# A change to a kernel

A Trainium2 kernel in raw Bass. Each change is traced through the code before it is run; then its result is given, and at the end why.

## The inputs

From the reference program:

~~~python
kernel_name = 'mk_decoder_preln_d4_seqx_r8_9ecb3f'
~~~

The reference program's inputs, by name, type and shape:

~~~text
x: float32 [32, 128, 128]
ctx_768: float32 [32, 120, 96]
mask_BxS2_bk0: bool [32, 120]
mask_BxS_bf1: bool [32, 128]
mask_BxS2_bf1: bool [32, 120]
L0_attn_in_proj: float32 [128, 64]
L0_attn_out_proj: float32 [64, 128]
L0_attn_frequencies: float32 [64]
L0_attn_decays: float32 [64]
L0_attn_ss_W: float32 [128, 128]
L0_attn_ss_b: float32 [128]
L0_attn_gate_W: float32 [128, 128]
L0_attn_gate_b: float32 [128]
L0_attn_fin_W: float32 [128, 128]
L0_attn_fin_b: float32 [128]
L0_xattn_Wq: float32 [128, 128]
L0_xattn_bq: float32 [128]
L0_xattn_Wk: float32 [96, 128]
L0_xattn_bk: float32 [128]
L0_xattn_Wv: float32 [96, 128]
L0_xattn_bv: float32 [128]
L0_xattn_Wo: float32 [128, 128]
L0_xattn_bo: float32 [128]
L0_xattn_ln_gamma: float32 [128]
L0_xattn_ln_beta: float32 [128]
L0_ffn_router_w: float32 [8, 128]
L0_ffn_w_gate: float32 [8, 128, 512]
L0_ffn_w_up: float32 [8, 128, 512]
L0_ffn_w_down: float32 [8, 512, 128]
L1_attn_Wproj: float32 [128, 384]
L1_attn_bproj: float32 [384]
L1_attn_W0: float32 [8, 8]
L1_attn_ln_g: float32 [8]
L1_attn_ln_b: float32 [8]
L1_attn_gn_g: float32 [128]
L1_attn_gn_b: float32 [128]
L1_attn_Wout: float32 [128, 128]
L1_attn_bout: float32 [128]
L1_xattn_ln_x_g: float32 [96]
L1_xattn_ln_x_b: float32 [96]
L1_xattn_ln_l_g: float32 [128]
L1_xattn_ln_l_b: float32 [128]
L1_xattn_qn_g: float32 [64]
L1_xattn_kn_g: float32 [64]
L1_xattn_Wq: float32 [128, 128]
L1_xattn_Wkv: float32 [256, 96]
L1_xattn_Wlkv: float32 [256, 128]
L1_xattn_Wo: float32 [128, 128]
L1_xattn_bo: float32 [128]
L1_ffn_gate_w: float32 [64, 128]
L1_ffn_gate_b: float32 [64]
L1_ffn_w1: float32 [64, 88, 128]
L1_ffn_w2: float32 [64, 128, 88]
L1_ffn_w3: float32 [64, 88, 128]
L1_ffn_ws1: float32 [176, 128]
L1_ffn_ws2: float32 [128, 176]
L1_ffn_ws3: float32 [176, 128]
L2_attn_W_qkv: float32 [384, 128]
L2_attn_W_out: float32 [128, 128]
L2_attn_b_out: float32 [128]
L2_xattn_Wq: float32 [128, 128]
L2_xattn_Wk: float32 [96, 128]
L2_xattn_Wv: float32 [96, 128]
L2_xattn_W_film_in: float32 [128, 256]
L2_xattn_b_film_in: float32 [256]
L2_xattn_W_film_out: float32 [128, 256]
L2_xattn_b_film_out: float32 [256]
L2_xattn_g_norm_in: float32 [128]
L2_xattn_b_norm_in: float32 [128]
L2_xattn_g_norm_out: float32 [128]
L2_xattn_b_norm_out: float32 [128]
L2_xattn_g_ffn: float32 [128]
L2_xattn_b_ffn: float32 [128]
L2_xattn_W1: float32 [128, 512]
L2_xattn_b1: float32 [512]
L2_xattn_W2: float32 [512, 128]
L2_xattn_b2: float32 [128]
L2_xattn_log_dt: float32 [128]
L2_xattn_A_re: float32 [128, 64]
L2_xattn_A_im: float32 [128, 64]
L2_xattn_C_re: float32 [128, 64]
L2_xattn_C_im: float32 [128, 64]
L2_xattn_D_skip: float32 [128]
L2_xattn_mod_gate: float32 []
L2_ffn_router_w: float32 [8, 128]
L2_ffn_actor_w1: float32 [50, 128]
L2_ffn_actor_b1: float32 [50]
L2_ffn_actor_w2: float32 [6, 50]
L2_ffn_actor_b2: float32 [6]
L2_ffn_gate_w: float32 [8, 336, 128]
L2_ffn_up_w: float32 [8, 336, 128]
L2_ffn_down_w: float32 [8, 128, 336]
L3_attn_gamma: float32 [128]
L3_attn_w_qkv: float32 [128, 3072]
L3_attn_w_out: float32 [1024, 128]
L3_xattn_q_w: float32 [128, 128]
L3_xattn_q_b: float32 [128]
L3_xattn_kv_w: float32 [96, 256]
L3_xattn_kv_b: float32 [256]
L3_xattn_proj_w: float32 [128, 128]
L3_xattn_proj_b: float32 [128]
L3_ffn_W_up: float32 [512, 128]
L3_ffn_W_down: float32 [128, 512]
L3_ffn_W_q: float32 [512, 128]
L3_ffn_keys: float32 [4, 64, 2, 64]
L3_ffn_down_embed: float32 [512, 128]
L3_ffn_up_embed: float32 [512, 128]
~~~

## The kernel

This version passes the check below. Parts that the changes do not touch are left out, as marked.

~~~python
from collections import namedtuple
from contextlib import ExitStack, contextmanager
import numpy as np
import concourse.bass as bass
from concourse import mybir
F32 = mybir.dt.float32
BF16 = mybir.dt.bfloat16
I32 = mybir.dt.int32
U8 = mybir.dt.uint8
U32 = mybir.dt.uint32
ALU = mybir.AluOpType
ACT = mybir.ActivationFunctionType
AX = mybir.AxisListType
NB, S, D = 32, 128, 128
SC, DC = 120, 96
P = 128
EPS = 1e-5
DMA = 16
# ... lines 19 to 33 left out
def phase(nc, label, names):
    with ExitStack() as ctx:
# ... lines 36 to 40 left out
        def sb(name, shape, dt=F32):
            return ctx.enter_context(nc.sbuf_tensor(f"{label}_{name}", shape, dt))
        def ps(name, shape, dt=F32):
            return ctx.enter_context(nc.psum_tensor(f"{label}_{name}", shape, dt))
        yield s, sb, ps
        nums = sorted(x.num for x in s)
# ... lines 47 to 61 stand in the diff
def row_stats(R, dve, i, chain):
    chain(dve.bn_stats(R.bn[:, 0], row(R.x, i)))
    chain(dve.bn_aggr(R.aggr[:, 0], R.bn[:, 0]))
    return dve.tensor_copy(row(R.stats, i), R.aggr[:, 0])
# ... lines 66 to 92 left out
U = 2
# ... lines 94 to 97 left out
PER = 4
def skewed(eng, depth, n=NB, per=PER):
    head = -(-depth // per) * per
    loops = (n - head) // per
    def fixed(t):
        return lambda lag: [(t - lag, (t - lag) % per)] if 0 <= t - lag < n else []
    def running(i, k):
        return lambda lag: [(i * per + (head + k - lag), (k - lag) % per)]
    for t in range(head):
        yield fixed(t)
    with eng.Fori(0, loops) as i:
        for k in range(per):
            yield running(i, k)
    for t in range(head + loops * per, n + depth):
        yield fixed(t)
def halved(eng, depth, n=2 * NB, per=PER):
    head = -(-depth // per) * per
    loops = (n - head) // per
    def fixed(t):
        return lambda lag: [((t - lag) // 2, (t - lag) % 2, t - lag, (t - lag) % per)] if 0 <= t - lag < n else []
    def running(i, k):
        return lambda lag: [(i * (per // 2) + (head + k - lag) // 2, (k - lag) % 2, i * per + (head + k - lag), (k - lag) % per)]
    for t in range(head):
        yield fixed(t)
    with eng.Fori(0, loops) as i:
        for k in range(per):
            yield running(i, k)
    for t in range(head + loops * per, n + depth):
        yield fixed(t)
def written_out(depth, n=NB, per=PER):
    def fixed(t):
        return lambda lag: [(t - lag, (t - lag) % per)] if 0 <= t - lag < n else []
    for t in range(n + depth):
        yield fixed(t)
# ... lines 132 to 151 left out
def turns_removed(dve, chain, arg, n):
    chain(dve.tensor_scalar(n, arg, float(1 / (2 * np.pi)), ROUND, ALU.mult, ALU.add))
    chain(dve.tensor_scalar(n, n, ROUND, None, ALU.subtract))
    for part in TWO_PI:
        chain(dve.scalar_tensor_tensor(out=arg, in0=n, scalar=-part, in1=arg, op0=ALU.mult, op1=ALU.add))
# ... lines 157 to 164 stand in the diff
        for u, b, n in held(i):
# ... lines 166 to 290 left out
def l0_attn(nc, R, A):
    NS, GROUP = 64, 32
    kernel_rows = nc.dram_tensor("kernel_rows", (P, 2 * S), F32, kind="Internal").ap()
    with phase(nc, "l0_attn", SSM + "var_ready rstd_ready shift_ready w_in vchain decay_ready phase_ready trig_ready envelope_ready "
# ... lines 295 to 314 left out
        with nc.Block() as block:
            @block.sync
            def _(sp):
# ... lines 318 to 327 left out
                sp.dma_start(R.ssm_rows, M.kpad[:]).then_inc(s.rows_out, DMA)
# ... lines 329 to 335 stand in the diff
                        pool.wait_ge(s.xhat_ready, n)
                        pool.tensor_copy(yrow[:, u], pair(y, b)).then_inc(s.y_ready, 1)
# ... lines 338 to 343 stand in the diff
# ... lines 344 to 347 left out
                dve.wait_ge(s.trig_ready, 2)
# ... lines 349 to 355 stand in the diff
                with dve.Fori(0, NB) as i:
                    normalised(R, dve, i, row(xall, i)).then_inc(s.all_normal, 1)
                ssm_tables(dve, chain, s, M)
                with dve.Fori(0, COARSE) as i:
# ... lines 360 to 436 left out
def l0_xattn(nc, R, A):
    H, HD, SUB = 16, 8, 4
    SCALE = HD ** -0.5
    with phase(nc, "l0_xattn", "var_ready rstd_ready shift_ready w_in ones_set vchain pchain xhat_ready ctx_ready xT_psum xT_ready "
# ... lines 441 to 443 left out
        wq, wo, wkv = sb("wq", [P, P]), sb("wo", [P, P]), sb("wkv", [DC + 1, 256])
# ... lines 445 to 447 left out
        kTm, va, ksq = sb("kTm", [P, PER, SUB, SC]), sb("va", [P, PER, H, 32]), sb("ksq", [P, P])
# ... lines 449 to 452 left out
        empty = sb("empty", [P, BLOCKS0 // CLEAR0, D + 2])
        p_s, p_a, p_c, p_av, p_r = ps("p_s", [P, 4, SUB * P]), ps("p_a", [P, 512]), ps("p_c", [P, 512]), ps("p_av", [P, SUB, P]), ps("p_r", [P, SUB, P])
        with nc.Block() as block:
            @block.sync
            def _(sp):
# ... lines 458 to 464 left out
                for c in range(CLEAR0):
                    sp.dma_start(R.slots0.rearrange("(p a) d -> p a d", p=P)[:, c * rows:(c + 1) * rows], empty[:]).then_inc(s.cleared, DMA)
                sp.wait_ge(s.cleared, CLEAR0 * DMA)
# ... lines 468 to 483 stand in the diff
                        pool.wait_ge(s.squares_k, b + 1)
# ... lines 485 to 490 left out
                    for b, u in item(4):
                        pool.wait_ge(s.lnvar_ready, b + 1)
                        chain(pool.tensor_tensor(ln[:, u % 2, 2:3], ln[:, u % 2, 1:2], eps[:], ALU.add))
                        pool.tensor_tensor(ln[:, u % 2, 3:4], ln[:, u % 2, 2:3], R.minus_half[:, 0:1], ALU.pow).then_inc(s.lnrstd_ready, 1)
# ... lines 495 to 507 stand in the diff
                        dve.wait_ge(s.rows_psum, b + 1)
                        av = p_r[:].rearrange("p m (j e) -> p m j e", j=4)
                        chain(dve.reciprocal(rden[:].rearrange("p (m j) -> p m j", m=SUB), av[:, :, :, HD]))
                        dve.tensor_tensor(heads[:, u % 2].rearrange("p (j m e) -> p m j e", m=SUB, j=4), av[:, :, :, 0:HD],
                                          rden[:].rearrange("p (m j) -> p m j", m=SUB).unsqueeze(3).broadcast_to((P, SUB, 4, HD)),
                                          ALU.mult).then_inc(s.heads_ready, 1)
                    for b, u in item(1):
                        dve.wait_ge(s.kT_psum, b + 1)
                        dve.tensor_tensor(kTm[:, u], p_c[:, 0:SC].unsqueeze(1).broadcast_to((P, SUB, SC)),
                                          head4[:].unsqueeze(2).broadcast_to((P, SUB, SC)), ALU.mult).then_inc(s.kT_ready, 1)
# ... lines 518 to 631 left out
def l0_route(nc, R, A, tab):
    E, REGION = 8, NB * P
    with phase(nc, "l0_route", "var_ready rstd_ready shift_ready w_in vchain xhat_ready xT_psum xT_ready logits_psum top_ready picks_ready "
# ... lines 635 to 642 left out
        past, which, gone = sb("past", [P, TILES0, E]), sb("which", [P, TILES0]), sb("gone", [P, TILES0])
        p_a, p_b = ps("p_a", [P, 512]), ps("p_b", [P, 512])
        with nc.Block() as block:
            @block.sync
            def _(sp):
                load(sp, A, s.w_in, [(router, "L0_ffn_router_w"), (lower, "c_before"), (dest, "c_dest2"), (first, "c_first"),
# ... lines 649 to 655 stand in the diff
# ... lines 656 to 660 left out
# ... lines 661 to 673 stand in the diff
# ... lines 674 to 682 left out
                        dve.tensor_tensor(x2[:, u, 1, D + 1:D + 2], d[:, u % 2], x2[:, u, 0, D + 1:D + 2], ALU.mult).then_inc(s.slot_ready, 1)
# ... lines 684 to 743 left out
        x, w, to, part = sb("x", [P, V, D + 2]), sb("w", [P, V, 2 * F * P]), sb("to", [P, V, 1], U32), sb("part", [P, V, 1])
        xT, sg, h, y, table = sb("xT", [P, 2, P]), sb("sg", [P, 2, F * P]), sb("h", [P, 2, F * P]), sb("y", [P, V, P]), sb("table", [P, 1])
        p_x, p_g, p_u, p_y = ps("p_x", [P, 512]), ps("p_g", [P, 2, 512]), ps("p_u", [P, 2, 512]), ps("p_y", [P, 512])
        x_in, w_in = [s.x0, s.x1, s.x2, s.x3], [s.w0, s.w1, s.w2, s.w3]
# ... lines 748 to 823 left out
def l0_combine(nc, R, A, ys):
    K, V = 2, 4
# ... lines 826 to 868 left out
def l1_attn(nc, R, A):
    H, HD = 16, 8
    W = 2 * P
    PAIRS = NB // 2
    with phase(nc, "l1_attn", "var_ready rstd_ready shift_ready w_in blocks_ready composed vchain xhat_ready xT_psum xT_ready proj_psum proj_read "
# ... lines 874 to 901 left out
        with nc.Block() as block:
            @block.sync
            def _(sp):
# ... lines 905 to 908 left out
# ... lines 909 to 915 stand in the diff
                        after(pool, s.out_taken, b)
                        pool.tensor_tensor(side(xb[:]), pair(R.x, b), both(bout), ALU.add).then_inc(s.xb_ready, 1)
# ... lines 918 to 924 stand in the diff
# ... lines 925 to 928 left out
                chain(dve.tensor_tensor(bproj[:, W:3 * P], bproj[:, W:3 * P], lnb[:], ALU.subtract))
# ... lines 930 to 932 left out
                dve.wait_ge(s.composed, 1)
# ... lines 934 to 969 left out
                for item in skewed(dve, 3, PAIRS):
# ... lines 971 to 1011 left out
                    for b, u in item(2):
                        dve.wait_ge(s.sqmean_psum, b + 1)
                        dve.tensor_scalar(st3[:, 0], p_m[:, 2 * H:4 * H], 1.0 / (HD * S), EPS, ALU.mult, ALU.add).then_inc(s.gnvar_ready, 1)
# ... lines 1015 to 1023 left out
# ... lines 1024 to 1030 stand in the diff
                                                  scale=R.rstd[:, bass.ds(b * 2 + r, 1)], bias=R.shift[:, bass.ds(b * 2 + r, 1)])
# ... lines 1032 to 1139 left out
def l1_xattn(nc, R, A, xb, ys, xTall):
    H, HD, K = 2, 64, P + SC
    N, TOP, CAP, FAR, CLEAR = 64, 6, 64, 8192, 4
    SLOTS, WIDE = N * CAP, D + 2
    with phase(nc, "l1_xattn", "var_ready rstd_ready var2_ready rstd2_ready w_in set_ready gammas_ready vchain pchain ctxvar_ready ctxrstd_ready z_ready "
# ... lines 1145 to 1151 stand in the diff
        ctxt, m4, mneg, onesb = sb("ctxt", [SC, NB, DC]), sb("m4", [1, NB, SC // 4], U32), sb("mneg", [1, NB, SC], BF16), sb("onesb", [1, P], BF16)
# ... lines 1153 to 1155 left out
        ssq, rms = sb("ssq", [P, PER, 7]), sb("rms", [P, PER, 7])
        vl, vc = sb("vl", [P, PER, H, HD + 1]), sb("vc", [SC, PER, H, HD + 1])
        qT, kT = sb("qT", [P, P]), sb("kT", [P, K])
        nm, nb, E, eT = sb("nm", [P, H]), sb("nb", [P, H]), sb("E", [P, H, K]), sb("eT", [P, 4, P])
# ... lines 1160 to 1162 left out
        empty, zero = sb("empty", [P, SLOTS // P // CLEAR, WIDE]), sb("zero", [P, 1024])
# ... lines 1164 to 1170 left out
        with nc.Block() as block:
            @block.sync
# ... lines 1173 to 1181 stand in the diff
                    sp.dma_start(xb.rearrange("(p a) d -> p a d", p=P)[:, c * rows:(c + 1) * rows], empty[:]).then_inc(s.cleared, DMA)
                parts = NB * P * TOP * D // P // 1024
                for c in range(parts):
                    sp.dma_start(ys.rearrange("(p a) d -> p (a d)", p=P)[:, c * 1024:(c + 1) * 1024], zero[:]).then_inc(s.filled, DMA)
                sp.wait_ge(s.filled, parts * DMA)
# ... lines 1187 to 1199 stand in the diff
                        if old:
                            pool.wait_ge(s.own_ready, old[0][0] + 1)
                        p = pool.tensor_tensor(rms[:, u], ssq[:, u], R.minus_half[:, 0:7], ALU.pow)
                        p.then_inc(s.rms_ready, 1)
                    for b, u in old:
                        if not item(2):
                            pool.wait_ge(s.own_ready, b + 1)
                            w = (u + 3) % PER
                            pool.tensor_tensor(rms[:, w, 6:7], ssq[:, w, 6:7], R.minus_half[:, 0:1], ALU.pow).then_inc(s.rms_ready, 1)
                    for b, u in item(0):
                        if u == 0:
                            pool.wait_ge(s.ctxvar_ready, b + PER)
                            chain(pool.tensor_tensor(st[:, :, 2], st[:, :, 1], eps[0:SC], ALU.add))
                            pool.tensor_tensor(st[:, :, 3], st[:, :, 2], R.minus_half[0:SC, 0:PER], ALU.pow).then_inc(s.ctxrstd_ready, PER)
                    for b, u in item(7):
                        pool.wait_ge(s.slot_ready, b + 1)
# ... lines 1216 to 1220 left out
                    pool.wait_ge(R.scattered[u], NB // PER * TOP * DMA)
# ... lines 1222 to 1231 stand in the diff
                chain(dve.memset(onesP[:], 1.0))
# ... lines 1233 to 1253 stand in the diff
                            for r in range(PER):
# ... lines 1255 to 1259 left out
                    for b, u in item(2):
# ... lines 1261 to 1263 left out
                        dve.tensor_scalar(ssq[:, u, 0:6], ssq[:, u, 0:6], 1.0 / HD, 1e-16, ALU.mult, ALU.max).then_inc(s.ssq_ready, 1)
# ... lines 1265 to 1309 left out
                    for b, u in item(4):
# ... lines 1311 to 1313 left out
                        chain(dve.bn_aggr(R.aggr[:, u], R.bn[:, u]))
# ... lines 1315 to 1321 stand in the diff
                    for b, u in item(7):
# ... lines 1323 to 1363 left out
                    for b, u in item(5):
                        act.wait_ge(s.logits_psum, b + 1)
# ... lines 1366 to 1374 stand in the diff
# ... lines 1375 to 1442 left out
        **{n: np.ascontiguousarray(np.tile(a[n], 2).reshape(P, 1)) for n in ("L1_xattn_qn_g", "L1_xattn_kn_g")},
# ... lines 1444 to 1502 left out
    chain(dve.scalar_tensor_tensor(out=wre[:], in0=er[:], scalar=2.0, in1=q[:], op0=ALU.mult, op1=ALU.mult))
    chain(dve.scalar_tensor_tensor(out=wim[:], in0=ei[:], scalar=2.0, in1=q[:], op0=ALU.mult, op1=ALU.mult))
# ... lines 1505 to 1538 left out
def l1_ffn(nc, R, A):
    E, K, CAP = 64, 6, 64
# ... lines 1541 to 1552 left out
        to, part = sb("to", [P, V, 1], U32), sb("part", [P, V, 1])
# ... lines 1554 to 1629 left out
def l1_out(nc, R, A, ys, xTall):
    K, V, FC, FP, SPLIT, eps = 6, 4, 2, 88, 3, 1e-6
    PAIRS, W, M = NB // 2, 2 * P, P + 1
# ... lines 1633 to 1819 left out
def l2_film(nc, R, A, toep, xin, film, M):
    H, TOP, HD = 4, 32, 32
    with phase(nc, "l2_film", "toeplitz_in mix_in var_ready rstd_ready shift_ready var2_ready rstd2_ready turned_psum scales_ready w_in vchain set_ready ctx_ready xhat_ready xT_psum xT_ready "
                   "kqv_psum kqv_ready scores_psum sc_ready max_ready exp_ready top_ready z_ready masked rz_ready diag_ready mT_psum mT_ready "
                   "c_psum c_ready film_psum xin_done film_done") as (s, sb, ps):
        wq, wkv, wf, bf, gate = sb("wq", [P, P]), sb("wkv", [DC, 256]), sb("wf", [P, 512]), sb("bf", [P, 512]), sb("gate", [P, 1])
# ... lines 1826 to 1828 left out
        m4, mneg, onesb = sb("m4", [1, NB, SC // 4], U32), sb("mneg", [1, NB, SC], BF16), sb("onesb", [1, P], BF16)
        tm4, tm = sb("tm4", [P, NB // 4], U32), sb("tm", [P, NB])
# ... lines 1831 to 1834 left out
        top, nm, e_t, z, rz = sb("top", [P, H, TOP]), sb("nm", [P, H]), sb("e_t", [P, H, TOP]), sb("z", [P, H]), sb("rz", [P, H])
# ... lines 1836 to 1839 left out
        with nc.Block() as block:
            @block.sync
            def _(sp):
                load(sp, A, s.w_in, [(wq, "L2_xattn_Wq"), (wkv, "L2_xattn_Wkv"), (wf, "L2_xattn_W_film"), (bf, "L2_xattn_b_film"),
                                     (gate, "L2_xattn_mod_gate"), (gam, "L2_xattn_g_norm_in"), (bet, "L2_xattn_b_norm_in"),
                                     (m4, "mask_BxS2_bf1"), (tm4, "mask_BxS_bf1"), (turn, "c_turn")])
# ... lines 1846 to 1849 left out
# ... lines 1850 to 1879 stand in the diff
# ... lines 1880 to 1938 left out
            def _(act):
                def diagonals(h):
# ... lines 1941 to 1947 stand in the diff
                            last = act.activation(e_t[:, h], top[:, h], ACT.Exp, bias=nm[:, h:h + 1], accum_out=z[:, h:h + 1])
                        last.then_inc(s.z_ready, 1)
                    for b, u in item(0):
                        after(act, s.xin_done, b - 3)
                        act.activation(xhat[:, u], row(R.x, b), ACT.Identity, scale=R.rstd[:, bass.ds(b, 1)],
                                       bias=R.shift[:, bass.ds(b, 1)]).then_inc(s.xhat_ready, 1)
# ... lines 1954 to 2036 left out
def l2_mix(nc, R, A, toep, xin, film, M):
    GROUP, FC, PAIRS = 32, 4, NB // 2
# ... lines 2039 to 2183 left out
def l2_ffn(nc, R, A):
    E, AH, K, I = 8, 50, 6, 336
# ... lines 2186 to 2190 left out
    with phase(nc, "l2_ffn", FLIP + "max_ready exps_ready ah_psum ah_ready+2 al_psum+2 al_ready+2 experts_in shares_ready turned_psum turned_ready rows_out "
# ... lines 2192 to 2205 left out
        with nc.Block() as block:
            @block.sync
            def _(sp):
# ... lines 2209 to 2216 left out
                for g in range(NG):
                    for c in range(CH):
                        after(sp, s.share_used, g * CH + c + 1 - RING)
                        for e, lo, hi in owners(c):
# ... lines 2221 to 2227 stand in the diff
                def added(b, v):
# ... lines 2229 to 2236 left out
                    for q in range(G):
# ... lines 2238 to 2244 stand in the diff
                        dve.wait_ge(s.al_psum, n + U)
                        dve.tensor_copy(row(al, b), p_o[:, u, 0:K]).then_inc(s.al_ready, 1)
                dve.wait_ge(s.al_ready, NB + U)
# ... lines 2248 to 2253 left out
                dve.tensor_tensor(tmp[:], L[:], wide(m1), ALU.subtract).then_inc(s.max_ready, 1)
# ... lines 2255 to 2368 left out
def l3_attn(nc, R, A):
    HD, NH, HALF = 64, 16, 8
    HC = HALF * HD // P
    with phase(nc, "l3_attn", "var_ready rstd_ready shift_ready w_in vchain squares_ready rms_ready mask_ready xhat_ready xT_psum xT_ready v_psum v_ready "
# ... lines 2373 to 2376 left out
        xhat, xT, ssq = sb("xhat", [P, 2, P]), sb("xT", [P, 2, P]), sb("ssq", [P, NB])
        qT, kT, v = sb("qT", [P, 2, HC, P]), sb("kT", [P, 2, HC, P]), sb("v", [P, PER, HALF, HD])
        nm, sums, rden = sb("nm", [P, 2, HALF]), sb("sums", [P, 2, HALF]), sb("rden", [P, HALF])
        E, eT, headsT = sb("E", [P, 2, HALF, P]), sb("eT", [P, HALF, P]), sb("headsT", [P, PER, HC, P])
        p_s, p_e, p_x, p_y = ps("p_s", [P, 2, 2, 512]), ps("p_e", [P, HALF, P]), ps("p_x", [P, 512]), ps("p_y", [P, 512])
        with nc.Block() as block:
            @block.sync
            def _(sp):
# ... lines 2385 to 2407 stand in the diff
                        dve.tensor_tensor(E[:, u % 2], E[:, u % 2], rden[:].unsqueeze(2).broadcast_to((P, HALF, P)), ALU.mult).then_inc(s.norm_ready, 1)
                    for b, hf, n, u in item(3):
                        dve.wait_ge(s.scores_psum, n + 1)
                        dve.tensor_reduce(nm[:, u % 2], p_s[:, u % 2].rearrange("p a (h t) -> p (a h) t", t=P), AX.X, ALU.max,
# ... lines 2412 to 2524 left out
def l3_xattn(nc, R, A):
    H, HD, SUB = 16, 8, 4
    with phase(nc, "l3_xattn", "var_ready rstd_ready shift_ready w_in ones_set vchain xhat_ready ctx_ready xT_psum xT_ready kT_psum kT_ready vq_psum qT_ready va_ready "
# ... lines 2528 to 2530 left out
        wq, wo, wkv, bq, bo = sb("wq", [P, P]), sb("wo", [P, P]), sb("wkv", [DC + 1, 256]), sb("bq", [P, 1]), sb("bo", [P, P])
        head4, slot4 = sb("head4", [P, SUB]), sb("slot4", [P, SUB])
        xhat, xT, cT = sb("xhat", [P, 2, P]), sb("xT", [P, P]), sb("cT", [DC + 1, 2, SC])
        qT, kTm, va = sb("qT", [P, 2, P]), sb("kTm", [P, 2, SUB, SC]), sb("va", [P, PER, H, 32])
        pick = sb("pick", [P, SUB, SC])
        nm, nmT, E, oT = sb("nm", [P, P]), sb("nmT", [P, P]), sb("E", [P, 4, SUB * P]), sb("oT", [P, SUB, P])
        rden, heads, headsT, xb = sb("rden", [P, H]), sb("heads", [P, P]), sb("headsT", [P, P]), sb("xb", [P, 2, P])
        p_s, p_a, p_c, p_av, p_r = ps("p_s", [P, 4, SUB * P]), ps("p_a", [P, 512]), ps("p_c", [P, 512]), ps("p_av", [P, SUB, P]), ps("p_r", [P, SUB, P])
        with nc.Block() as block:
            @block.sync
            def _(sp):
                load(sp, A, s.w_in, [(wq, "L3_xattn_q_w"), (wo, "L3_xattn_proj_w"), (bq, "L3_xattn_q_b"), (bo, "L3_xattn_proj_b"),
                                     (head4, "c_head4"), (slot4, "c_slot4")])
                sp.dma_start(wkv[0:DC], A["L3_xattn_kv_w"]).then_inc(s.w_in, DMA)
# ... lines 2545 to 2553 stand in the diff
# ... lines 2554 to 2556 left out
# ... lines 2557 to 2571 stand in the diff
                                          p_s[:, :, 0:SUB * SC].rearrange("p j (m k) -> p j m k", m=SUB), AX.X, ALU.max, negate=True).then_inc(s.max_ready, 1)
# ... lines 2573 to 2577 left out
                    for b, u in item(1):
                        dve.wait_ge(s.kT_psum, b + 1)
                        dve.tensor_tensor(kTm[:, u % 2], p_c[:, 0:SC].unsqueeze(1).broadcast_to((P, SUB, SC)),
                                          head4[:].unsqueeze(2).broadcast_to((P, SUB, SC)), ALU.mult).then_inc(s.kT_ready, 1)
# ... lines 2582 to 2685 left out
def l3_ffn(nc, R, A):
    H, NK, K, NE, HF = 4, 64, 8, 512, 4
    NG_, NC = H * NE, H * 2 * K * K
    W, PAIRS, PER2, PER_W = 2 * P, NB // 2, 2, 4
    with phase(nc, "l3_ffn", "var_ready rstd_ready shift_ready w_in vchain xhat_ready xT_psum xT_ready q_psum q_ready sim_psum sums_ready cut_ready exp_ready "
                   "dot_psum w_ready silu_ready rest_added up_psum h_ready wT_psum wT_ready out_psum out_taken") as (s, sb, ps):
        wq, keys, down = sb("wq", [P, NE]), sb("keys", [P, HF, P]), sb("down", [P, NE])
# ... lines 2693 to 2702 left out
        with nc.Block() as block:
            @block.sync
            def _(sp):
                load(sp, A, s.w_in, [(wq, "L3_ffn_W_q"), (keys, "L3_ffn_keys"), (down, "L3_ffn_down_embed"), (up, "L3_ffn_up_embed"),
# ... lines 2707 to 2717 stand in the diff
                    last = w[:, v, r].rearrange("p (h k) -> p h k", h=H)[:, :, NE - 1]
                    dve.tensor_tensor(last, last, rest[:, u, r * H:(r + 1) * H], ALU.add).then_inc(s.rest_added, 1)
                for item in skewed(dve, 3, PAIRS, PER_W):
# ... lines 2721 to 2771 left out
            def _(act):
# ... lines 2773 to 2783 left out
                def exps(b, v, r):
# ... lines 2785 to 2791 stand in the diff
                                                  scale=R.rstd[:, bass.ds(b * 2 + r, 1)], bias=R.shift[:, bass.ds(b * 2 + r, 1)])
# ... lines 2793 to 2904 left out
        def sb(name, shape, dt=F32):
            return ctx.enter_context(nc.sbuf_tensor(name, shape, dt))
        R = Named()
        R.x = sb("x", [P, NB, D])
        R.stats = sb("stats", [P, NB, 2])
        R.vareps = sb("vareps", [P, NB])
        R.rstd = sb("rstd", [P, NB])
        R.shift = sb("shift", [P, NB])
        R.minus_half = sb("minus_half", [P, NB])
        R.bn = sb("bn", [P, 8, 6])
        R.aggr = sb("aggr", [P, 8, 2])
        R.ident = sb("ident", [P, P])
        R.ones = sb("ones", [P, P])
        R.onesb = sb("onesb", [P, P], BF16)
        R.ctxT = sb("ctxT", [DC + 1, NB, SC])
        R.causal = sb("causal", [P, P])
        R.head8 = sb("head8", [P, 16])
        R.cap = sb("cap", [P, P])
        R.ssm_rows = nc.dram_tensor("ssm_rows", (P, 2 * S), F32, kind="Internal").ap()
        R.share_rows = nc.dram_tensor("share_rows", (8 * NB * P,), F32, kind="Internal").ap()
        R.scattered = [ctx.enter_context(nc.semaphore(f"scattered{u}")) for u in range(PER)]
        R.slots0 = nc.dram_tensor("slots0_in", (BLOCKS0 * P, D + 2), F32, kind="Internal").ap()
        R.sent0 = [ctx.enter_context(nc.semaphore(f"sent0_{u}")) for u in range(4)]
        R.stored0 = [ctx.enter_context(nc.semaphore(f"stored0_{u}")) for u in range(4)]
        R.stored = [ctx.enter_context(nc.semaphore(f"stored{u}")) for u in range(4)]
# ... lines 2930 to 2974 left out
    A = {n: nc.dram_tensor(f"in_{n}", a.shape, mybir.dt.from_np(a.dtype), kind="ExternalInput").ap()
         for n, a in arrays.items()}
# ... lines 2977 to 2980 left out
~~~

## The check

Each version is built for the chip and then run in the instruction-level simulator with its race detector on. The run must end, and the outputs must be finite and agree with the reference within bounds. A version can fail by a data race, a semaphore race, a deadlock, NaN or inf, wrong values, a read of memory that it has not written, or a refusal by the build. The simulator fills memory that was never written with NaN and refuses most reads of bytes that still belong to an earlier tile.

## Change 1, to the kernel above

~~~diff
--- before.py
+++ after.py
@@ -47,15 +47,24 @@
         for n in nums:
             nc.gpsimd.sem_clear(range(n, n + 1))
         nc.all_engine_barrier()
-def norm_vector(R, dve, s):
+FIRST = 4
+def norm_begin(R, dve, s):
     dve.tensor_scalar(R.vareps[:], R.stats[:, :, 1], EPS, None, ALU.add).then_inc(s.var_ready, 1)
+def norm_first(R, dve, s):
     dve.wait_ge(s.rstd_ready, 1)
-    dve.scalar_tensor_tensor(out=R.shift[:], in0=R.stats[:, :, 0], scalar=-1.0, in1=R.rstd[:],
+    dve.scalar_tensor_tensor(out=R.shift[:, 0:FIRST], in0=R.stats[:, 0:FIRST, 0], scalar=-1.0, in1=R.rstd[:, 0:FIRST],
                              op0=ALU.mult, op1=ALU.mult).then_inc(s.shift_ready, 1)
     dve.wait_ge(s.shift_ready, 1)
-def norm_pool(R, pool, s):
+def norm_rest(R, dve, s):
+    dve.wait_ge(s.rstd_ready, 2)
+    dve.scalar_tensor_tensor(out=R.shift[:, FIRST:], in0=R.stats[:, FIRST:, 0], scalar=-1.0, in1=R.rstd[:, FIRST:],
+                             op0=ALU.mult, op1=ALU.mult).then_inc(s.shift_ready, 1)
+    dve.wait_ge(s.shift_ready, 2)
+def roots_first(R, pool, s):
     pool.wait_ge(s.var_ready, 1)
-    pool.tensor_tensor(R.rstd[:], R.vareps[:], R.minus_half[:], ALU.pow).then_inc(s.rstd_ready, 1)
+    pool.tensor_tensor(R.rstd[:, 0:FIRST], R.vareps[:, 0:FIRST], R.minus_half[:, 0:FIRST], ALU.pow).then_inc(s.rstd_ready, 1)
+def roots_rest(R, pool, s):
+    pool.tensor_tensor(R.rstd[:, FIRST:], R.vareps[:, FIRST:], R.minus_half[:, FIRST:], ALU.pow).then_inc(s.rstd_ready, 1)
 def normalised(R, dve, i, out):
     return dve.tensor_scalar(out, row(R.x, i), R.rstd[:, bass.ds(i, 1)], R.shift[:, bass.ds(i, 1)],
                              ALU.mult, ALU.add)
@@ -157,8 +166,10 @@
     chain(dve.tensor_scalar(arg, arg, 3.1415925, -3.1415925, ALU.min, ALU.max))
 def flip_vector(R, dve, s, T):
     E = T.router.shape[1]
-    with dve.Fori(0, NB // 4 // U) as i:
+    for i in range(NB // 4 // U):
         for u, b, n in held(i):
+            if b == 1:
+                norm_rest(R, dve, s)
             for r in range(4):
                 last = normalised(R, dve, b * 4 + r, T.xhat[:, u, r])
             last.then_inc(s.xhat_ready, 1)
@@ -329,7 +340,8 @@
                 sp.wait_ge(s.rows_out, DMA)
             @block.gpsimd
             def _(pool):
-                norm_pool(R, pool, s)
+                roots_first(R, pool, s)
+                roots_rest(R, pool, s)
                 pool.wait_ge(s.conv_copied, 4)
                 with pool.Fori(0, NB // 2 // U) as i:
                     for u, b, n in held(i):
@@ -338,6 +350,7 @@
             @block.vector
             def _(dve):
                 chain = Chain(dve, s.vchain)
+                norm_begin(R, dve, s)
                 dve.wait_ge(s.w_in, 11 * DMA)
                 chain(dve.tensor_scalar(rate[:, 0:1], freq[:], float(np.float32(2 * np.pi)), None, ALU.mult))
                 chain(dve.tensor_scalar(arg[:], times[:], rate[:, 0:1], None, ALU.mult))
@@ -349,7 +362,8 @@
                 chain(dve.tensor_tensor(arg[:], arg[:], arg[:], ALU.mult))
                 chain(dve.tensor_scalar(arg[:], arg[:], -2.0, 1.0, ALU.mult, ALU.add))
                 dve.tensor_tensor(arg[:], arg[:], env[:], ALU.mult).then_inc(s.kernel_ready, 1)
-                norm_vector(R, dve, s)
+                norm_first(R, dve, s)
+                norm_rest(R, dve, s)
                 chain(dve.memset(kpad[:, S:2 * S], 0.0))
                 dve.wait_ge(s.kernel_psum, 1)
                 dve.tensor_copy(kpad[:, 0:S], p_t[:, 0, 0:S]).then_inc(s.padded, 1)
@@ -468,16 +482,18 @@
             @block.gpsimd
             def _(pool):
                 chain = Chain(pool, s.pchain)
+                roots_first(R, pool, s)
                 chain(pool.memset(eps[:], EPS))
-                norm_pool(R, pool, s)
                 pool.memset(empty[:, :, 0:D], 0.0).then_inc(s.empty_ready, 1)
                 pool.memset(empty[:, :, D:D + 2], 65536.0).then_inc(s.empty_ready, 1)
                 pool.wait_ge(s.w_in, 11 * DMA)
-                for item in skewed(pool, 5):
+                for t, item in enumerate(skewed(pool, 5)):
                     chain.restart()
                     for b, u in item(0):
                         after(pool, s.kT_psum, b - 1)
                         pool.tensor_copy(cT[:, u % 2], row(R.ctxT, b)).then_inc(s.ctx_ready, 1)
+                    if t == 1:
+                        roots_rest(R, pool, s)
                     for b, u in item(4):
                         pool.tensor_tensor(xb[:, u % 2], row(R.x, b), bet[:], ALU.add).then_inc(s.xb_ready, 1)
                     for b, u in item(1):
@@ -495,13 +511,16 @@
             @block.vector
             def _(dve):
                 chain = Steps(dve, s.vchain)
-                norm_vector(R, dve, s)
+                norm_begin(R, dve, s)
                 dve.memset(sums[:], 1.0)
                 chain(dve.memset(va[:], 0.0))
                 dve.memset(va[:, :, :, HD:HD + 1], 1.0).then_inc(s.ones_set, 1)
+                norm_first(R, dve, s)
                 dve.wait_ge(s.w_in, 11 * DMA)
-                for item in skewed(dve, 5):
+                for t, item in enumerate(skewed(dve, 5)):
                     chain.restart()
+                    if t == 3:
+                        norm_rest(R, dve, s)
                     for b, u in item(0):
                         normalised(R, dve, b, xhat[:, u % 2]).then_inc(s.xhat_ready, 1)
                     for b, u in item(4):
@@ -649,7 +668,8 @@
                                      (steps, "c_steps"), (order, "c_order"), (upto, "c_upto")])
             @block.gpsimd
             def _(pool):
-                norm_pool(R, pool, s)
+                roots_first(R, pool, s)
+                roots_rest(R, pool, s)
                 last = pool.to_reg(BLOCKS0 * P - 1)
                 for b in range(NB):
                     pool.wait_ge(s.slot_ready, b + 1)
@@ -661,13 +681,16 @@
             @block.vector
             def _(dve):
                 chain = Steps(dve, s.vchain)
-                norm_vector(R, dve, s)
+                norm_begin(R, dve, s)
                 chain(dve.memset(onesb[:], 1.0))
+                norm_first(R, dve, s)
                 dve.wait_ge(s.w_in, 7 * DMA)
                 chain(dve.tensor_copy(lowerb[:], lower[:]))
                 chain(dve.tensor_copy(base[:], first[:]))
-                for item in skewed(dve, 6):
+                for t, item in enumerate(skewed(dve, 6)):
                     chain.restart()
+                    if t == 3:
+                        norm_rest(R, dve, s)
                     for b, u in item(0):
                         normalised(R, dve, b, xh[:, u]).then_inc(s.xhat_ready, 1)
                     for b, u in item(2):
@@ -909,7 +932,8 @@
                 sp.dma_start(bproj[:, 0:3 * P], A["L1_attn_bproj"]).then_inc(s.w_in, DMA)
             @block.gpsimd
             def _(pool):
-                norm_pool(R, pool, s)
+                roots_first(R, pool, s)
+                roots_rest(R, pool, s)
                 pool.wait_ge(s.composed, 2)
                 for item in skewed(pool, 3, PAIRS):
                     for b, u in item(2):
@@ -918,7 +942,9 @@
             @block.vector
             def _(dve):
                 chain = Steps(dve, s.vchain)
-                norm_vector(R, dve, s)
+                norm_begin(R, dve, s)
+                norm_first(R, dve, s)
+                norm_rest(R, dve, s)
                 dve.wait_ge(s.w_in, 13 * DMA)
                 chain(dve.memset(eps[:], EPS))
                 chain(dve.tensor_copy(bwide[:], bqk[:].unsqueeze(2).broadcast_to((P, 2, P))))
@@ -1024,7 +1050,9 @@
             def _(act):
                 act.wait_ge(s.shift_ready, 1)
                 act.wait_ge(s.blocks_ready, 1)
-                for item in skewed(act, 3, PAIRS):
+                for t, item in enumerate(skewed(act, 3, PAIRS)):
+                    if t == 2:
+                        act.wait_ge(s.shift_ready, 2)
                     for b, u in item(0):
                         for r in range(2):
                             last = act.activation(xhat[:, r * P:(r + 1) * P], row(R.x, b * 2 + r), ACT.Identity,
@@ -1145,7 +1173,7 @@
                    "zT_psum lT_ready rows_psum rows_ready ssq_ready rms_ready kn_ready qkT_psum qkT_ready scores_psum shift_ready exp_ready "
                    "eT_psum eT_ready av_psum heads_ready headsT_psum headsT_ready out_psum "
                    "zero_ready cleared filled own_ready xr_ready xhat_ready xhatT_psum xhatT_ready logits_psum logits_ready lmax_ready lexp_ready picks_ready cum_psum cum_ready "
-                   "slot_ready ") as (s, sb, ps):
+                   "slot_ready mask_ready tokens_in others_in ") as (s, sb, ps):
         wl, wc, wo, bo = sb("wl", [P, 3 * P]), sb("wc", [DC, 2 * P]), sb("wo", [P, P]), sb("bo", [P, P])
         gl, bl, gc, bc = sb("gl", [P, 1]), sb("bl", [P, 1]), sb("gc", [DC, 1]), sb("bc", [DC, 1])
         gq, gk, eps, var2 = sb("gq", [P, 1]), sb("gk", [P, 1]), sb("eps", [P, PER]), sb("var2", [P, NB])
@@ -1173,9 +1201,11 @@
             def _(sp):
                 load(sp, A, s.w_in, [(wl, "L1_xattn_Wl"), (wc, "L1_xattn_Wkv"), (wo, "L1_xattn_Wo"), (bo, "L1_xattn_bo"),
                                      (gl, "L1_xattn_ln_l_g"), (bl, "L1_xattn_ln_l_b"), (gc, "L1_xattn_ln_x_g"), (bc, "L1_xattn_ln_x_b"),
-                                     (gq, "L1_xattn_qn_g"), (gk, "L1_xattn_kn_g"), (ctxt, "ctx_tokens"), (m4, "mask_BxS2_bk0"),
+                                     (gq, "L1_xattn_qn_g"), (gk, "L1_xattn_kn_g"), (m4, "mask_BxS2_bk0"),
                                      (router, "L1_ffn_gate_w"), (gb, "L1_ffn_gate_b"), (lower, "c_before"), (far, "c_far"),
                                      (dest, "c_dest")])
+                sp.dma_start(ctxt[:, 0:FIRST], A["ctx_tokens"][:, 0:FIRST]).then_inc(s.tokens_in, DMA)
+                sp.dma_start(ctxt[:, FIRST:], A["ctx_tokens"][:, FIRST:]).then_inc(s.others_in, DMA)
                 sp.wait_ge(s.zero_ready, 1)
                 rows = SLOTS // P // CLEAR
                 for c in range(CLEAR):
@@ -1187,13 +1217,18 @@
             @block.gpsimd
             def _(pool):
                 chain = Chain(pool, s.pchain)
-                norm_pool(R, pool, s)
+                roots_first(R, pool, s)
                 chain(pool.memset(eps[:], EPS))
                 pool.wait_ge(s.var2_ready, 1)
-                pool.tensor_tensor(var2[:], var2[:], R.minus_half[:], ALU.pow).then_inc(s.rstd2_ready, 1)
-                pool.wait_ge(s.w_in, 17 * DMA)
+                pool.tensor_tensor(var2[:, 0:FIRST], var2[:, 0:FIRST], R.minus_half[:, 0:FIRST], ALU.pow).then_inc(s.rstd2_ready, 1)
+                pool.wait_ge(s.w_in, 16 * DMA)
                 last = pool.to_reg(SLOTS - 1)
-                for item in written_out(9):
+                for t, item in enumerate(written_out(9)):
+                    if t == 1:
+                        roots_rest(R, pool, s)
+                    if t == 2:
+                        pool.wait_ge(s.var2_ready, 2)
+                        pool.tensor_tensor(var2[:, FIRST:], var2[:, FIRST:], R.minus_half[:, FIRST:], ALU.pow).then_inc(s.rstd2_ready, 1)
                     old = item(5)
                     for b, u in item(2):
                         pool.wait_ge(s.ssq_ready, b + 1)
@@ -1222,10 +1257,7 @@
             @block.vector
             def _(dve):
                 chain = Steps(dve, s.vchain)
-                chain(dve.memset(empty[:], 0.0))
-                dve.memset(zero[:], 0.0)
-                dve.memset(empty[:, :, D:D + 1], 65536.0).then_inc(s.zero_ready, 1)
-                dve.tensor_scalar(R.vareps[:], R.stats[:, :, 1], EPS, None, ALU.add).then_inc(s.var_ready, 1)
+                norm_begin(R, dve, s)
                 chain(dve.memset(vl[:, :, :, HD:HD + 1], 1.0))
                 chain(dve.memset(ssq[:], 1.0))
                 chain(dve.memset(onesb[:], 1.0))
@@ -1233,21 +1265,41 @@
                 chain(dve.memset(tot[:], 0.0))
                 dve.memset(vc[:, :, :, HD:HD + 1], 1.0).then_inc(s.set_ready, 1)
                 dve.wait_ge(s.set_ready, 1)
+                def squared(lo, hi):
+                    chain(dve.tensor_tensor(var2[:, lo:hi], R.stats[:, lo:hi, 1], R.rstd[:, lo:hi], ALU.mult))
+                    chain(dve.tensor_tensor(var2[:, lo:hi], var2[:, lo:hi], R.rstd[:, lo:hi], ALU.mult))
+                    dve.tensor_scalar(var2[:, lo:hi], var2[:, lo:hi], EPS, None, ALU.add).then_inc(s.var2_ready, 1)
+                def composed(lo, hi):
+                    chain(dve.tensor_tensor(R.rstd[:, lo:hi], R.rstd[:, lo:hi], var2[:, lo:hi], ALU.mult))
+                    chain(dve.scalar_tensor_tensor(out=R.shift[:, lo:hi], in0=R.stats[:, lo:hi, 0], scalar=-1.0, in1=R.rstd[:, lo:hi],
+                                                   op0=ALU.mult, op1=ALU.mult))
                 dve.wait_ge(s.rstd_ready, 1)
-                chain(dve.tensor_tensor(var2[:], R.stats[:, :, 1], R.rstd[:], ALU.mult))
-                chain(dve.tensor_tensor(var2[:], var2[:], R.rstd[:], ALU.mult))
-                dve.tensor_scalar(var2[:], var2[:], EPS, None, ALU.add).then_inc(s.var2_ready, 1)
-                dve.wait_ge(s.w_in, 17 * DMA)
-                chain(dve.tensor_scalar(mneg[:], m4[:].bitcast(U8), 1.0, 1e30, ALU.subtract, ALU.mult))
+                squared(0, FIRST)
+                chain(dve.memset(empty[:], 0.0))
+                dve.memset(zero[:], 0.0)
+                dve.memset(empty[:, :, D:D + 1], 65536.0).then_inc(s.zero_ready, 1)
+                dve.wait_ge(s.w_in, 16 * DMA)
+                chain(dve.tensor_scalar(mneg[:, 0:FIRST], m4[:, 0:FIRST].bitcast(U8), 1.0, 1e30, ALU.subtract, ALU.mult))
                 chain(dve.tensor_copy(lowerb[:], lower[:]))
                 dve.scalar_tensor_tensor(out=gq[:], in0=gq[:], scalar=HD ** -0.5, in1=gk[:], op0=ALU.mult, op1=ALU.mult).then_inc(s.gammas_ready, 1)
                 dve.wait_ge(s.rstd2_ready, 1)
-                chain(dve.tensor_tensor(R.rstd[:], R.rstd[:], var2[:], ALU.mult))
-                chain(dve.scalar_tensor_tensor(out=R.shift[:], in0=R.stats[:, :, 0], scalar=-1.0, in1=R.rstd[:], op0=ALU.mult, op1=ALU.mult))
-                for item in skewed(dve, 9):
+                composed(0, FIRST)
+                for t, item in enumerate(skewed(dve, 9)):
                     chain.restart()
+                    if t == 1:
+                        dve.tensor_scalar(mneg[:, FIRST:], m4[:, FIRST:].bitcast(U8), 1.0, 1e30, ALU.subtract, ALU.mult).then_inc(s.mask_ready, 1)
+                    if t == 2:
+                        dve.wait_ge(s.rstd_ready, 2)
+                        squared(FIRST, NB)
+                    if t == 3:
+                        dve.wait_ge(s.rstd2_ready, 2)
+                        composed(FIRST, NB)
                     for b, u in item(0):
                         if u == 0:
+                            if t == 0:
+                                dve.wait_ge(s.tokens_in, DMA)
+                            elif t == PER:
+                                dve.wait_ge(s.others_in, DMA)
                             for r in range(PER):
                                 last = dve.bn_stats(bn[:, r], row(ctxt, b + r))
                             chain(last)
@@ -1315,7 +1367,7 @@
                         dve.tensor_scalar(ssq[:, (u + 3) % PER, 6:7], R.aggr[:, u, 1:2], EPS, None, ALU.add).then_inc(s.own_ready, 1)
             @block.scalar
             def _(act):
-                act.wait_ge(s.w_in, 17 * DMA)
+                act.wait_ge(s.w_in, 16 * DMA)
                 act.wait_ge(s.set_ready, 1)
                 act.wait_ge(s.gammas_ready, 1)
                 for item in skewed(act, 9):
@@ -1366,9 +1418,11 @@
                         act.activation(lg[:], p_k[:, 384:384 + N], ACT.Copy).then_inc(s.logits_ready, 1)
             @block.tensor
             def _(pe):
-                pe.wait_ge(s.w_in, 17 * DMA)
+                pe.wait_ge(s.w_in, 16 * DMA)
                 pe.wait_ge(s.gammas_ready, 1)
-                for item in skewed(pe, 9):
+                for t, item in enumerate(skewed(pe, 9)):
+                    if t == 3:
+                        pe.wait_ge(s.mask_ready, 1)
                     for b, u in item(7):
                         pe.wait_ge(s.picks_ready, b + 1)
                         for new, _ in item(2):
@@ -1850,30 +1904,32 @@
                 sp.wait_ge(s.mix_in, 8 * DMA)
             @block.gpsimd
             def _(pool):
-                norm_pool(R, pool, s)
-                for item in skewed(pool, 3):
+                roots_first(R, pool, s)
+                for t, item in enumerate(skewed(pool, 3)):
+                    if t == 1:
+                        roots_rest(R, pool, s)
                     for b, u in item(0):
                         after(pool, s.kqv_psum, b - 1)
                         pool.tensor_copy(cT[:, u % 2], row(R.ctxT, b)[0:DC]).then_inc(s.ctx_ready, 1)
-                        if isinstance(b, int) and b == 1:
+                        if t == 1:
                             pool.wait_ge(s.var2_ready, 1)
                             pool.tensor_tensor(rs2[:], v2[:], R.minus_half[:], ALU.pow).then_inc(s.rstd2_ready, 1)
             @block.vector
             def _(dve):
                 chain = Steps(dve, s.vchain)
-                dve.tensor_scalar(R.vareps[:], R.stats[:, :, 1], EPS, None, ALU.add).then_inc(s.var_ready, 1)
+                norm_begin(R, dve, s)
                 dve.tensor_copy(onesb[:], R.ones[0:1, :])
                 dve.tensor_copy(ones3[:], R.ones[0:3, :])
-                dve.wait_ge(s.rstd_ready, 1)
-                dve.scalar_tensor_tensor(out=R.shift[:], in0=R.stats[:, :, 0], scalar=-1.0, in1=R.rstd[:],
-                                         op0=ALU.mult, op1=ALU.mult).then_inc(s.shift_ready, 1)
+                norm_first(R, dve, s)
+                dve.wait_ge(s.w_in, 10 * DMA)
+                dve.tensor_scalar(wq[:], wq[:], HD ** -0.5, None, ALU.mult)
+                dve.tensor_scalar(mneg[:, 0:FIRST], m4[:, 0:FIRST].bitcast(U8), 1.0, 1e30, ALU.subtract, ALU.mult).then_inc(s.set_ready, 1)
+                dve.tensor_scalar(mneg[:, FIRST:], m4[:, FIRST:].bitcast(U8), 1.0, 1e30, ALU.subtract, ALU.mult)
+                dve.tensor_copy(tm[:], tm4[:].bitcast(U8))
+                norm_rest(R, dve, s)
                 chain(dve.tensor_tensor(v2[:], R.stats[:, :, 1], R.rstd[:], ALU.mult))
                 chain(dve.tensor_tensor(v2[:], v2[:], R.rstd[:], ALU.mult))
                 dve.tensor_scalar(v2[:], v2[:], EPS, None, ALU.add).then_inc(s.var2_ready, 1)
-                dve.wait_ge(s.w_in, 10 * DMA)
-                dve.tensor_scalar(wq[:], wq[:], HD ** -0.5, None, ALU.mult)
-                dve.tensor_scalar(mneg[:], m4[:].bitcast(U8), 1.0, 1e30, ALU.subtract, ALU.mult).then_inc(s.set_ready, 1)
-                dve.tensor_copy(tm[:], tm4[:].bitcast(U8))
                 dve.tensor_scalar(wf[:], wf[:], gate[:], None, ALU.mult)
                 chain(dve.tensor_scalar(bf[:], bf[:], gate[:], None, ALU.mult))
                 scales = bf[:].rearrange("p (k a d) -> p k a d", k=2, a=2)[:, :, 0]
@@ -1941,7 +1997,9 @@
                     act.activation(diag[:, h, 0], R.ident[:], ACT.Copy, scale=rz[:, h:h + 1])
                     return act.activation(diag[:, h, 1], turn[:], ACT.Copy, scale=rz[:, h:h + 1])
                 act.wait_ge(s.shift_ready, 1)
-                for item in skewed(act, 3):
+                for t, item in enumerate(skewed(act, 3)):
+                    if t == 3:
+                        act.wait_ge(s.shift_ready, 2)
                     for b, u in item(2):
                         act.wait_ge(s.top_ready, b + 1)
                         for h in range(H):
@@ -2221,7 +2279,8 @@
                             sp.dma_start(share[lo:hi, c % RING], share_rows[e:e + 1, g].broadcast_to((hi - lo, 512))).then_inc(share_in[c % RING], DMA)
             @block.gpsimd
             def _(pool):
-                norm_pool(R, pool, s)
+                roots_first(R, pool, s)
+                roots_rest(R, pool, s)
             @block.vector
             def _(dve):
                 chain = Steps(dve, s.vchain)
@@ -2238,7 +2297,8 @@
                         last = dve.bn_aggr(R.aggr[:, q], R.bn[:, q])
                     chain(last)
                     chain(dve.tensor_copy(R.stats[:, bass.ds(b * G, G), :], R.aggr[:, 0:G]))
-                norm_vector(R, dve, s)
+                norm_begin(R, dve, s)
+                norm_first(R, dve, s)
                 flip_vector(R, dve, s, T)
                 with dve.Fori(0, NB // U) as i:
                     for u, b, n in held(i):
@@ -2385,23 +2445,39 @@
                 load(sp, A, s.w_in, [(wqkv, "L3_attn_w_qkv"), (wout, "L3_attn_w_out"), (gam, "L3_attn_gamma")])
             @block.gpsimd
             def _(pool):
-                norm_pool(R, pool, s)
+                roots_first(R, pool, s)
                 pool.wait_ge(s.squares_ready, 1)
-                pool.tensor_tensor(ssq[:], ssq[:], R.minus_half[:], ALU.pow).then_inc(s.rms_ready, 1)
+                pool.tensor_tensor(ssq[:, 0:FIRST], ssq[:, 0:FIRST], R.minus_half[:, 0:FIRST], ALU.pow).then_inc(s.rms_ready, 1)
+                roots_rest(R, pool, s)
+                pool.wait_ge(s.squares_ready, 2)
+                pool.tensor_tensor(ssq[:, FIRST:], ssq[:, FIRST:], R.minus_half[:, FIRST:], ALU.pow).then_inc(s.rms_ready, 1)
             @block.vector
             def _(dve):
                 chain = Steps(dve, s.vchain)
-                norm_vector(R, dve, s)
-                chain(dve.tensor_tensor(ssq[:], R.stats[:, :, 1], R.rstd[:], ALU.mult))
-                chain(dve.scalar_tensor_tensor(out=ssq[:], in0=ssq[:], scalar=float(D), in1=R.rstd[:], op0=ALU.mult, op1=ALU.mult))
-                dve.tensor_scalar(ssq[:], ssq[:], 1e-24, None, ALU.max).then_inc(s.squares_ready, 1)
+                def squared(lo, hi):
+                    chain(dve.tensor_tensor(ssq[:, lo:hi], R.stats[:, lo:hi, 1], R.rstd[:, lo:hi], ALU.mult))
+                    chain(dve.scalar_tensor_tensor(out=ssq[:, lo:hi], in0=ssq[:, lo:hi], scalar=float(D), in1=R.rstd[:, lo:hi],
+                                                   op0=ALU.mult, op1=ALU.mult))
+                    dve.tensor_scalar(ssq[:, lo:hi], ssq[:, lo:hi], 1e-24, None, ALU.max).then_inc(s.squares_ready, 1)
+                def scaled(lo, hi):
+                    for t in (R.rstd, R.shift):
+                        chain(dve.scalar_tensor_tensor(out=t[:, lo:hi], in0=ssq[:, lo:hi], scalar=float(D) ** 0.5, in1=t[:, lo:hi],
+                                                       op0=ALU.mult, op1=ALU.mult))
+                norm_begin(R, dve, s)
                 dve.tensor_copy(identb[:], R.ident[:])
                 dve.tensor_copy(maskb[:], R.causal[:].unsqueeze(1).broadcast_to((P, 4, P))).then_inc(s.mask_ready, 1)
+                norm_first(R, dve, s)
+                squared(0, FIRST)
                 dve.wait_ge(s.rms_ready, 1)
-                for t in (R.rstd, R.shift):
-                    chain(dve.scalar_tensor_tensor(out=t[:], in0=ssq[:], scalar=float(D) ** 0.5, in1=t[:], op0=ALU.mult, op1=ALU.mult))
-                for item in halved(dve, 5):
+                scaled(0, FIRST)
+                for k, item in enumerate(halved(dve, 5)):
                     chain.restart()
+                    if k == 2:
+                        norm_rest(R, dve, s)
+                        squared(FIRST, NB)
+                    if k == 5:
+                        dve.wait_ge(s.rms_ready, 2)
+                        scaled(FIRST, NB)
                     for b, hf, n, u in item(4):
                         dve.wait_ge(s.exp_ready, n * 2 + 2)
                         chain(dve.reciprocal(rden[:], sums[:, u % 2]))
@@ -2545,9 +2621,11 @@
                 sp.dma_start(wkv[DC:DC + 1], A["L3_xattn_kv_b"]).then_inc(s.w_in, DMA)
             @block.gpsimd
             def _(pool):
-                norm_pool(R, pool, s)
+                roots_first(R, pool, s)
                 pool.wait_ge(s.w_in, 8 * DMA)
-                for item in skewed(pool, 4):
+                for t, item in enumerate(skewed(pool, 4)):
+                    if t == 2:
+                        roots_rest(R, pool, s)
                     for b, u in item(0):
                         after(pool, s.kT_psum, b - 1)
                         pool.tensor_copy(cT[:, u % 2], row(R.ctxT, b)).then_inc(s.ctx_ready, 1)
@@ -2557,15 +2635,18 @@
             @block.vector
             def _(dve):
                 chain = Steps(dve, s.vchain)
-                norm_vector(R, dve, s)
+                norm_begin(R, dve, s)
+                dve.memset(nm[:], 0.0)
+                chain(dve.memset(va[:], 0.0))
+                dve.memset(va[:, :, :, HD:HD + 1], 1.0)
+                norm_first(R, dve, s)
                 dve.wait_ge(s.w_in, 8 * DMA)
                 dve.tensor_scalar(bq[:], bq[:], HD ** -0.5, None, ALU.mult)
-                dve.memset(nm[:], 0.0)
-                dve.tensor_copy(pick[:], slot4[:].unsqueeze(2).broadcast_to((P, SUB, SC)))
-                chain(dve.memset(va[:], 0.0))
-                dve.memset(va[:, :, :, HD:HD + 1], 1.0).then_inc(s.ones_set, 1)
-                for item in skewed(dve, 4):
+                dve.tensor_copy(pick[:], slot4[:].unsqueeze(2).broadcast_to((P, SUB, SC))).then_inc(s.ones_set, 1)
+                for t, item in enumerate(skewed(dve, 4)):
                     chain.restart()
+                    if t == 3:
+                        norm_rest(R, dve, s)
                     for b, u in item(2):
                         dve.wait_ge(s.scores_psum, b + 1)
                         dve.tensor_reduce(nm[:].rearrange("p (j r) -> p j r", j=4)[:, :, 0:SUB],
@@ -2707,11 +2788,14 @@
                                      (wup, "L3_ffn_W_up"), (wdn, "L3_ffn_W_down")])
             @block.gpsimd
             def _(pool):
-                norm_pool(R, pool, s)
+                roots_first(R, pool, s)
+                roots_rest(R, pool, s)
             @block.vector
             def _(dve):
                 chain = Steps(dve, s.vchain)
-                norm_vector(R, dve, s)
+                norm_begin(R, dve, s)
+                norm_first(R, dve, s)
+                norm_rest(R, dve, s)
                 def added(b, v, r):
                     u = v % PER2
                     dve.wait_ge(s.silu_ready, b * 2 + (r + 1))
@@ -2785,7 +2869,9 @@
                     act.wait_ge(s.sums_ready, b * 2 + (r + 1))
                     return act.activation(w[:, v, r], sums[:, v % PER2, r], ACT.Exp)
                 act.wait_ge(s.shift_ready, 1)
-                for item in skewed(act, 3, PAIRS, PER_W):
+                for t, item in enumerate(skewed(act, 3, PAIRS, PER_W)):
+                    if t == 2:
+                        act.wait_ge(s.shift_ready, 2)
                     for b, v in item(0):
                         for r in range(2):
                             last = act.activation(xhat[:, r * P:(r + 1) * P], row(R.x, b * 2 + r), ACT.Identity,
~~~

### Trace

1. The hunks in order.
   - Helpers: `norm_vector`/`norm_pool` become `norm_begin`, `norm_first`, `norm_rest`, `roots_first`, `roots_rest`. They split `R.rstd` and `R.shift` at column 4; `rstd_ready` and `shift_ready` now reach 2.
   - `flip_vector`: `Fori` becomes a Python loop, with `norm_rest` at b == 1.
   - l0_attn, l1_attn, l3_ffn: both halves before the loops; Act gains a wait in the last two.
   - l0_xattn, l0_route, l3_xattn: `norm_rest` at t == 3.
   - l1_xattn: `ctxt` load split over `tokens_in`/`others_in`, `w_in` 17 to 16, `mneg`, `var2`, `rstd`, `shift` split, memsets moved, `mask_ready` added.
   - l2_film: `mneg` split, `norm_rest` before `v2`, Act wait at t == 3.
   - l2_ffn: calls replaced.
   - l3_attn: `ssq`, `rms_ready`, `squares_ready` split.

2. Helpers. `roots_rest` has no wait; is `R.vareps[:, 4:]` written? `norm_begin` writes all 32 columns under the single `var_ready` increment, and `roots_first` waits for it earlier on the same queue. The two pows touch columns 0..3 and 4..31, so neither feeds the other. The Vector side waits `rstd_ready` 1, then 2; both increments come from Pool instructions whose work is partition-local and queue FIFO. `norm_first` and `norm_rest` each wait for their own `shift_ready` value, so a later read of the shift is behind a semaphore, which the Trainium skill's VectorE page demands even on one engine. Closed.

3. l0_attn. `norm_begin` now precedes the `w_in` wait. `R.stats` comes from an earlier phase, which ends in a barrier. Pool runs both roots after `var_ready`, then its `conv_copied` wait. Neither root needs a Vector instruction later than `norm_begin`. Closed.

4. l0_xattn. Depth 5, PER 4: head = 8, so t 0..7 are Python steps and `t == 1`, `t == 3` occur once each, outside the `Fori`. Pool: t=0 copies cT; t=1 copies cT[1] with `after(..., 0)`, then issues `roots_rest` ahead of `item(4)` and `item(1)`. Vector at t=3 waits for `rstd_ready` 2, already on its way. Rows read by `item(0)`: t=0,1,2,3 use columns 0..3; t=4 uses column 4, after `norm_rest`. Could `R.stats[4:]` be overwritten for the next phase before t=3? The earliest finished row has the largest lag, 5, hence t=5. Closed.

5. l0_route. Depth 6, head 8; same t=3 argument, with both roots at the head of Pool's queue. l1_attn and l3_ffn on Act: pairs at t=0 read columns 0,1, at t=1 2,3, at t=2 4,5; the `shift_ready` 2 wait stands at t == 2 ahead of `item(0)`. Vector has issued `norm_rest` before its loop, so no cycle forms.

6. `flip_vector`: range(4), U = 2, so b = 0..7. b=0 reads columns 0..3; `norm_rest` sits at b=1, which reads 4..7; the last b=7 reads 28..31. The body of `held` is left out, but plain integers are taken by `row` and `bass.ds` in the written-out steps elsewhere. l2_ffn's Pool issues both roots and nothing else printed, so no wait is missing.

7. l1_xattn, counts. The list holds wl wc wo bo gl bl gc bc gq gk m4 router gb lower far dest: 16. All four printed consumers changed to 16 * DMA. `ctxt` has two transfers, each on its own semaphore, so partial increments of one cannot meet the wait of the other. Vector waits `tokens_in` at t=0, where bn_stats reads b = 0..3, and `others_in` at t=4, where it reads 4..7; head is 12, so t=4 is a fixed step. Any later reader of `ctxt` follows ctxvar/ctxrstd, hence these waits.

8. l1_xattn, cycle hunt. Vector before the loop: `rstd_ready` 1, `squared(0, 4)` increments `var2_ready`, memsets, `w_in`, `rstd2_ready` 1, `composed(0, 4)`. Pool serves these in order before `w_in`. Pool t=0 waits `ctxvar_ready` 4, made by Vector t=0; Pool t=1 issues `roots_rest`; Pool t=2 waits `var2_ready` 2. Vector t=2 waits `rstd_ready` 2 and then runs `squared(4, 32)`, before any of its t=2 items. Pool then raises `rstd2_ready` to 2, which Vector needs at t=3. Does Vector at t ≤ 2 need Pool's `rms` of t=2? `ssq_ready` for b=0 arises from Vector `item(2)` at t=2, after `squared`. No cycle shows.

9. l1_xattn, data. `composed(0,4)` writes `R.rstd[0:4]` while Pool's `roots_rest` writes 4..31: disjoint. `var2` splits likewise. `mneg[:, 4:]` is written at t=1 with `mask_ready`; PE waits at t=3, when its newest b is 2. `zero_ready` still follows the chained memset of `empty`, the memset of `zero` and the 65536 column. The U8 bitcast of `m4[:, 0:4]` yields [1, 4, 120], matching `mneg`.

10. l2_film. Of `mneg`, the first `set_ready` increment now covers only rows 0..3. Does PE meet row 4 unordered? Row 4's xhat comes from Act after `shift_ready` 2 at t=3, which Vector raises after writing `mneg[:, 4:]`. Tensor waits for row 4's xhat before it reads `mneg` row 4, so the order carries over. `wq` is scaled before `set_ready`. Pool at t=1 issues `roots_rest`, then waits `var2_ready`; Vector's `v2` needs `rstd_ready` 2 from that very `roots_rest`, earlier in the queue. Closed.

11. l3_attn. Depth 5, head 8, two halves per row: row 4 starts at t=8. k=2 runs `norm_rest` and `squared(4, 32)`; Pool issues `roots_rest` before waiting `squares_ready` 2; k=5 waits `rms_ready` 2 and scales. All precede t=8. First half: `squared(0,4)` needs `rstd_ready` 1, and Pool's `roots_first` comes before its `squares_ready` 1 wait. Closed.

12. l3_xattn. `ones_set` moves onto the `pick` copy, after the bq scaling and the va memsets, so a waiter sees all of them. The zero memset of `va` is still chained before the ones, and `nm` lies ahead of that chain. `pick` is no longer followed by a chain; its readers are left out, and any behind `ones_set` are ordered. Pool's `roots_rest` at t=2 precedes Vector's wait at t=3.

13. Weighing. The riskiest new accesses are the late `mneg` rows in l2_film and the l1_xattn handoff at t=2/3; the `shift_ready` 2 wait on Act and the `squared` placement at the start of t=2 close them. Unseen readers of `pick`, and unseen callers of the old helpers, leave a small doubt. The forecast is a pass.

Verdict before the run: it passes the check (chance of passing: 86 in 100).

### Result

The version passed the check. It also gave the right result on a Trainium2 chip.

## Why change 1 passed

A near version failed with a semaphore race:

~~~text
SemaphoreRace: DVE (I-7529) waits for semaphore $168 l1_xattn_tokens_in >= 16, which can be met by SP (I-7054) (incremented it to 16) and also by SP (I-7055) (incremented it to 32): on hardware the wait may pass after either.
~~~

From that version to this one:

~~~diff
--- before.py
+++ after.py
@@ -1174,5 +1174,5 @@
                    "eT_psum eT_ready av_psum heads_ready headsT_psum headsT_ready out_psum "
                    "zero_ready cleared filled own_ready xr_ready xhat_ready xhatT_psum xhatT_ready logits_psum logits_ready lmax_ready lexp_ready picks_ready cum_psum cum_ready "
-                   "slot_ready mask_ready tokens_in ") as (s, sb, ps):
+                   "slot_ready mask_ready tokens_in others_in ") as (s, sb, ps):
         wl, wc, wo, bo = sb("wl", [P, 3 * P]), sb("wc", [DC, 2 * P]), sb("wo", [P, P]), sb("bo", [P, P])
         gl, bl, gc, bc = sb("gl", [P, 1]), sb("bl", [P, 1]), sb("gc", [DC, 1]), sb("bc", [DC, 1])
@@ -1205,6 +1205,6 @@
                                      (router, "L1_ffn_gate_w"), (gb, "L1_ffn_gate_b"), (lower, "c_before"), (far, "c_far"),
                                      (dest, "c_dest")])
-                for lo, hi in ((0, FIRST), (FIRST, NB)):
-                    sp.dma_start(ctxt[:, lo:hi], A["ctx_tokens"][:, lo:hi]).then_inc(s.tokens_in, DMA)
+                sp.dma_start(ctxt[:, 0:FIRST], A["ctx_tokens"][:, 0:FIRST]).then_inc(s.tokens_in, DMA)
+                sp.dma_start(ctxt[:, FIRST:], A["ctx_tokens"][:, FIRST:]).then_inc(s.others_in, DMA)
                 sp.wait_ge(s.zero_ready, 1)
                 rows = SLOTS // P // CLEAR
@@ -1300,5 +1300,5 @@
                                 dve.wait_ge(s.tokens_in, DMA)
                             elif t == PER:
-                                dve.wait_ge(s.tokens_in, 2 * DMA)
+                                dve.wait_ge(s.others_in, DMA)
                             for r in range(PER):
                                 last = dve.bn_stats(bn[:, r], row(ctxt, b + r))
~~~

The split load of `ctxt` is where the change could most easily have broken. SP issues two transfers back to back, with no wait between them, and Vector reads the first part at t == 0. What keeps that right is `sp.dma_start(ctxt[:, FIRST:], A["ctx_tokens"][:, FIRST:]).then_inc(s.others_in, DMA)`: the second transfer counts on its own semaphore, so `dve.wait_ge(s.tokens_in, DMA)` can be met only by the transfer of columns 0 to 3, and `dve.wait_ge(s.others_in, DMA)` at `t == PER` only by the rest.

The near version put both transfers on `tokens_in` and waited for `DMA`, later `2 * DMA`. Its message names that first wait: `tokens_in >= 16` "can be met by SP (I-7054) (incremented it to 16) and also by SP (I-7055) (incremented it to 32)". The deciding rule comes from the message and from the Trainium skill's DMA page: two DMAs in flight that share a semaphore can fill each other's count, because each engine's completion adds to it separately. A count of 16 then need not mean that the first four rows have landed, and `bn_stats` could read stale bytes. That stale read is not run.

The trace in hindsight. The forecast was right. Step 7 decided it: each transfer "on its own semaphore, so partial increments of one cannot meet the wait of the other", which is exactly the near version's fault. Its count of 16 loads for `w_in` recounts correctly, as do the head sizes 8 and 12 and the b ranges of `flip_vector`. Step 6 rested on the left-out body of `held`; step 12 on left-out readers of `pick`; step 13 kept unseen callers of the old helpers as a doubt. The pass settles these three for the simulator's check, and the chip run gave the right result. Step 13 ranked the late `mneg` rows and the t=2/3 handoff as riskiest, above the token load.

To carry over. When one DMA load is split so that a consumer can start on the first part, check that each part has its own semaphore if both are in flight together; a threshold of 16 on a shared one can be met by the other transfer.
